# A change to a kernel

A Trainium2 kernel in raw Bass. Each change is traced through the code before it is run; then its result is given, and at the end why.

## The inputs

The reference program's inputs, by name, type and shape:

~~~text
x: float32 [512, 512]
src: int32 [16896]
dst: int32 [16896]
edge_type_2: int32 [16896]
L0_gnn_Wq: float32 [512, 512]
L0_gnn_bq: float32 [512]
L0_gnn_Wk: float32 [512, 512]
L0_gnn_bk: float32 [512]
L0_gnn_Wv: float32 [512, 512]
L0_gnn_bv: float32 [512]
L0_gnn_Wo: float32 [512, 512]
L0_gnn_bo: float32 [512]
L0_gnn_W1: float32 [512, 1024]
L0_gnn_b1: float32 [1024]
L0_gnn_W2: float32 [1024, 512]
L0_gnn_b2: float32 [512]
L0_gnn_g1: float32 [512]
L0_gnn_be1: float32 [512]
L0_gnn_g2: float32 [512]
L0_gnn_be2: float32 [512]
L1_gnn_lin_W: float32 [512, 512]
L1_gnn_lin_b: float32 [512]
L1_gnn_lin_a: float32 [512]
L1_gnn_conv_W1: float32 [2, 512, 512]
L1_gnn_conv_b1: float32 [2, 512]
L1_gnn_conv_a: float32 [2]
L1_gnn_conv_W2: float32 [2, 512, 512]
L1_gnn_conv_b2: float32 [2, 512]
L1_gnn_bn_gamma: float32 [2, 512]
L1_gnn_bn_beta: float32 [2, 512]
L2_gnn_W: float32 [512, 512]
L2_gnn_b: float32 [512]
L3_gnn_basis1: float32 [30, 512, 512]
L3_gnn_att1: float32 [2, 30]
L3_gnn_gate_w1: float32 [2, 512, 1]
L3_gnn_root1: float32 [512, 512]
L3_gnn_bias1: float32 [512]
L3_gnn_basis2: float32 [30, 512, 512]
L3_gnn_att2: float32 [2, 30]
L3_gnn_gate_w2: float32 [2, 512, 1]
L3_gnn_root2: float32 [512, 512]
L3_gnn_bias2: float32 [512]
~~~

## The kernel

This version passes the check below. Parts that the changes do not touch are left out, as marked.

~~~python
from contextlib import ExitStack
import concourse.bass as bass
import numpy as np
from concourse import mybir
F32 = mybir.dt.float32
F32R = mybir.dt.float32r
BF16 = mybir.dt.bfloat16
F16 = mybir.dt.float16
I32 = mybir.dt.int32
ALU = mybir.AluOpType
ACT = mybir.ActivationFunctionType
P = 128
N = 512
D = 512
C = D // P
HEADS = 8
HD = D // HEADS
EDGES = 16896
ECH = EDGES // P
LN_EPS = 1e-5
FIELDS = 2 * C
FBITS = 3
UNIT_BITS = FBITS * (FIELDS - 1)
TOO_MANY = 1.0e6
HOT = 16
FIRST_TILE, TILE_EVERY = 2, 10
TILE_LAG = 8
def act_hots(n):
    return n // 5 * 3 + (0, 0, 1, 1, 2)[n % 5]
def on_act(n):
    return act_hots(n + 1) > act_hots(n)
assert EDGES % P == 0 and FBITS * FIELDS <= 24
BASES = 30
RELS = 2
KB = C * BASES
Q = RELS * C
COLT = 4
UNITS = P // COLT
BATCH = 4
BATCHES = UNITS // BATCH
EARLY_UNITS = 8
WEIGHTS = ("q", "k", "v", "o", "f1a", "f1b", "f2a", "f2b", "lin",
           "c1_0", "c2_0", "c1_1", "c2_1", "gcn", "root1", "root2")
PLACE = {"q": 0, "k": 1, "v": 2, "o": 3, "f1a": "hT", "f1b": "hT", "f2a": "hT", "f2b": 0, "lin": 1,
         "c1_0": "hT", "c2_0": "hT", "c1_1": "hT", "c2_1": "hT", "gcn": "hT", "root1": 2, "root2": 3}
PARTS = {"f1a": (0, "k_psum", C), "f1b": (1, "o_psum", C), "lin": (1, "ff1_psum", 2 * C),
         "c1_0": (0, "ff2_psum", C), "c2_0": (1, "lin_psum", C), "c1_1": (0, "c1_0_psum", C),
         "c2_1": (1, "c2_0_psum", C), "gcn": (0, "c1_1_psum", C)}
IN_PARTS = tuple(PARTS)
LAST_READ = {"f1a": ("v_psum", C), "f1b": ("weight_parts", C), "f2a": ("weight_parts", 2 * C),
# ... lines 51 to 54 left out
T_ORDER = ("h1T", "hT2", "agg0", "agg1", "agg2")
ROWS = ("bv", "bo", "g1", "be1", "b2", "g2", "be2", "lin_b", "lin_a", "gcn_b", "bias1", "bias2")
RSLOTS = 5
COLS = {}
# ... lines 59 to 61 left out
NCOLS = sum(n for _, n in COLS.values())
def build(nc, x, src, dst, etype, weights, rows, cols, alphas, att, basis, scratch, out):
    with ExitStack() as ctx:
        def sb(name, shape, dt=F32):
            return ctx.enter_context(nc.sbuf_tensor(name, shape, dt))
        names = {}
        def sem(name):
            if name not in names:
                names[name] = ctx.enter_context(nc.semaphore(name))
            return names[name]
        bank = [ctx.enter_context(nc.psum_tensor(f"bank{i}", [P, N], F32)) for i in range(8)]
        def places(first, then):
            with ExitStack() as early:
                a = [early.enter_context(nc.sbuf_tensor(*t)) for t in first]
            return a + [ctx.enter_context(nc.sbuf_tensor(*t)) for t in then]
        xr = sb("xr", [P, C, D])
        hr = sb("hr", [P, C, D])
        hT = sb("hT", [P, C, D])
# ... lines 80 to 118 left out
        gate = sb("gate", [P, 2, C, RELS])
# ... lines 120 to 129 left out
        def col(name, i=0, n=1):
            at = COLS[name][0]
            return colsb[:, at + i:at + i + n]
        def row(name):
            return rring[:, ROWS.index(name) % RSLOTS, :]
        def weight(name):
            slot = PLACE[name]
            return hT[:, :, :] if slot == "hT" else (wring01, wring23)[slot // 2][:, slot % 2, :, :]
        def weight_parts(name):
            return ((w0_hi, w0_lo), (w1_hi, w1_lo))[PARTS[name][0]]
        def need_row(eng, name):
            i = ROWS.index(name)
            eng.wait_ge(sem(f"row_slot{i % RSLOTS}_loaded"), 16 * (i // RSLOTS + 1))
        def need_weight(eng, name):
            place = [w for w in WEIGHTS if PLACE[w] == PLACE[name]]
            eng.wait_ge(sem(f"weight_{PLACE[name]}_loaded"), 16 * (place.index(name) + 1))
        def st(use, c, a, b=None):
            return stat[:, use, c, a:(a + 1 if b is None else b)]
        def norms(use, c):
            return 2 * C + 2 * c + use - 1 if use in (2, 3) else use * C + c + 1
        def blk(t, c):
            return slice(c * t, (c + 1) * t)
        with nc.Block() as block:
# ... lines 153 to 186 left out
            def _(pool):
# ... lines 188 to 201 left out
                def load_weight(name):
                    i = WEIGHTS.index(name)
                    last, tiles = LAST_READ[name]
                    pool.wait_ge(sem(last), tiles)
                    pool.dma_start(weight(name), weights[i]).then_inc(sem(f"weight_{PLACE[name]}_loaded"), 16)
                def load_row(name, last):
                    i = ROWS.index(name)
                    pool.wait_ge(sem(last), C)
                    pool.dma_start(row(name), rows[i, :].partition_broadcast(P)).then_inc(
                        sem(f"row_slot{i % RSLOTS}_loaded"), 16)
                def load_w(layer):
                    for par in range(2):
                        pool.wait_ge(sem(f"w_stored{par}"), (layer + 1) * (BATCHES // 2) * COLT * 16)
                    if layer:
                        pool.wait_ge(sem("w_lo"), RELS)
                    else:
                        pool.wait_ge(sem("gcn_psum"), C)
                    pool.dma_start(qkw[:, :, :], scratch[layer]).then_inc(sem("w_loaded"), 16)
# ... lines 220 to 236 left out
            def _(act):
                def root(use, c):
                    act.wait_ge(sem("var_inverse"), norms(use, c))
                    act.activation(st(use, c, 9), st(use, c, 8), ACT.Sqrt).then_inc(sem("rstd"), 1)
                def relu_norm(use, c, done):
                    root(use, c)
                    act.wait_ge(sem(f"nbias{use}"), c + 1)
                    act.activation(hr[:, c, :], xr[:, c, :], ACT.Relu, scale=st(use, c, 9),
                                   bias=st(use, c, 10)).then_inc(sem(done), 1)
                def turn(done, dest, c):
                    act.wait_ge(sem(done + "_psum"), c + 1)
                    act.copy(dest[:, :, blk(P, c)],
                             bank[4 + c % 2][:, :].rearrange("p (f n) -> p f n", f=C)).then_inc(
                                 sem("T_hi" if done in T_ORDER else done), 1)
                def split_weight(name):
                    need_weight(act, name)
                    act.wait_ge(sem(PARTS[name][1]), PARTS[name][2])
                    if name == "c1_0":
                        act.wait_ge(sem("weight_parts"), 3 * C)
                    for k in range(C):
                        act.copy(weight_parts(name)[0][:, k, :], weight(name)[:, k, :]).then_inc(
                            sem("weight_hi"), 1)
                def take(done, dest, c, bias=0.0, func=ACT.Identity, b=None):
                    act.wait_ge(sem(done + "_psum"), c + 1)
                    act.activation(dest, bank[c % C][:, :], func, bias=bias).then_inc(
                        sem("T_hi" if done in T_ORDER else b or done), 1)
                unit = iter(range(2 * UNITS))
                def stage_units(n):
                    for u in (next(unit) for _ in range(n)):
                        b = u // BATCH
                        act.wait_ge(sem("basis_used"), u + 1)
                        if b >= 2 and u % BATCH == 0:
                            act.wait_ge(sem(f"w_stored{b % 2}"), (b // 2) * COLT * 16)
                        act.copy(stage[:, b % 2, u % BATCH, :], bank[6 + u % 2][:, :]).then_inc(
                            sem("stage_ready"), 1)
                def qk_take(t):
                    which, c = divmod(t, C)
                    if which == 0:
                        act.wait_ge(sem("bq8"), 1)
                        act.wait_ge(sem("q_psum"), c + 1)
                        act.activation(qT[:, c, :], bank[c][:, :], ACT.Identity, scale=HD ** -0.5,
                                       bias=bq8[:, c:c + 1]).then_inc(sem("q"), 1)
                    else:
                        take("k", kT[:, c, :], c, col("bk", c))
                def distances(i):
                    n = my_chunks[i]
                    if i >= 2:
                        act.wait_ge(sem("act_hot_ready"), i - 1)
                    act.activation(distance[:, i % 2, :], iota[:, 0:P], ACT.Abs, scale=-1.0,
                                   bias=dst_lo[:, n:n + 1]).then_inc(sem("distance"), 1)
                my_chunks = [n for n in range(ECH) if on_act(n)]
                for c in range(C):
                    root(0, c)
                for c in range(C):
                    act.wait_ge(sem("nbias0"), c + 1)
# ... lines 292 to 296 left out
                for c in range(C):
                    turn("hT0", hT, c)
                for n in range(ECH):
                    if on_act(n):
# ... lines 301 to 306 left out
                        act.activation(hot_d[:, n % HOT, :], distance[:, i % 2, :], ACT.Relu,
                                       scale=minus_w[:, n:n + 1], bias=weight_f[:, n:n + 1]).then_inc(
                                           sem("act_hot_ready"), 1)
                    t, at = divmod(n - FIRST_TILE - TILE_LAG, TILE_EVERY)
                    if at == 0 and 0 <= t < 2 * C:
                        if t == 0:
                            act.wait_ge(sem("cols_loaded"), 32)
                        qk_take(t)
                stage_units(4)
                act.wait_ge(sem("digits"), C)
                act.activation(cnt[:, 0, :, :], digits[:, 0:C, :], ACT.Copy,
                               accum_out=tally[:, 0:1]).then_inc(sem("counts0"), 1)
                stage_units(EARLY_UNITS - 4)
                for it in range(2 * C):
                    for half in range(2):
                        act.wait_ge(sem("centred"), 2 * it + half + 1)
                        sc = s01[:, (it % 2) * C + 2 * half:(it % 2) * C + 2 * half + 2, :]
                        act.activation(sc, sc, ACT.Exp).then_inc(sem("exped"), 1)
                    stage_units(BATCH)
                    if it == 0:
                        split_weight("f1a")
                stage_units(2)
                act.wait_ge(sem("pv_used"), 2 * C)
                for c in range(C):
                    act.copy(s0[:, c, :], bank[c][:, :]).then_inc(sem("ao"), 1)
                root(1, 0)
                root(1, 1)
                turn("adjT", adjT, 0)
                turn("adjT", adjT, 1)
                root(1, 2)
                turn("adjT", adjT, 2)
                turn("adjT", adjT, 3)
                root(1, 3)
                stage_units(2)
                for c in range(C):
                    turn("h1T", hT_hi, c)
                split_weight("f1b")
                for t in range(2 * C):
                    take("ff1", s01[:, t, :], t, col("b1", t), ACT.Relu)
                split_weight("lin")
                for c in range(C):
                    if c == C - 1:
                        turn("hT2", hT_hi, 0)
                        turn("hT2", hT_hi, 1)
                    root(2, c)
                    if c == C - 1:
                        turn("hT2", hT_hi, 2)
                    relu_norm(3, c, "h2")
                turn("hT2", hT_hi, 3)
                split_weight("c1_0")
                def batch_norm(l, c):
                    act.wait_ge(sem(f"bnb{l}"), c + 1)
                    act.activation(s1[:, c, :], s1[:, c, :], ACT.Relu, scale=st(4 + l, c, 10),
                                   bias=st(4 + l, c, 11)).then_inc(sem(f"bn{l}"), 1)
                def x3_hi(c):
                    act.wait_ge(sem("x3_psum"), c + 1)
                    act.copy(x_hi[:, :, blk(P, c)],
                             bank[4 + c % 2][:, :].rearrange("p (f n) -> p f n", f=C)).then_inc(sem("x3_hi"), 1)
                for c in range(C):
# ... lines 366 to 368 left out
                for l in range(2):
                    for c in range(C):
                        take(f"c1_{l}", s0[:, c, :], c, col("c1b", l * C + c), b=f"c1_{l}_sum")
                    split_weight("gcn" if l else "c1_1")
                    take(f"c2_{l}", s1[:, 0, :], 0, col("c2b", l * C))
                    take(f"c2_{l}", s1[:, 1, :], 1, col("c2b", l * C + 1))
                    root(4 + l, 0)
                    root(4 + l, 1)
                    take(f"c2_{l}", s1[:, 2, :], 2, col("c2b", l * C + 2))
                    batch_norm(l, 0)
                    root(4 + l, 2)
                    batch_norm(l, 1)
                    take(f"c2_{l}", s1[:, 3, :], 3, col("c2b", l * C + 3))
                    if l == 0:
                        batch_norm(0, 2)
                        root(4, 3)
                        x3_hi(0)
                        x3_hi(1)
                        batch_norm(0, 3)
                        stage_units(2)
                        take("agg1", hT_hi[:, 0, :], 0)
                        x3_hi(2)
                        take("agg1", hT_hi[:, 1, :], 1)
                        x3_hi(3)
                        take("agg1", hT_hi[:, 2, :], 2)
                        take("agg1", hT_hi[:, 3, :], 3)
                        split_weight("c2_1")
                        stage_units(2)
                    else:
                        batch_norm(1, 2)
                        root(5, 3)
                        stage_units(1)
                        batch_norm(1, 3)
                        stage_units(5)
                act.wait_ge(sem("deg"), 1)
                act.activation(gcn_s[:, :, 2], gcn_s[:, :, 1], ACT.Sqrt).then_inc(sem("dinv"), 1)
                root(6, 0)
                for c in range(C):
                    if c + 1 < C:
                        root(6, c + 1)
                    act.wait_ge(sem("gcn_nb"), c + 1)
                    act.activation(hr[:, c, :], xr[:, c, :], ACT.Relu, scale=gcn_s[:, c, 3:4],
                                   bias=gcn_s[:, c, 4:5]).then_inc(sem("h_gcn"), 1)
                    act.wait_ge(sem("h_gcn"), c + 1)
                    act.copy(x_hi[:, c, :], hr[:, c, :]).then_inc(sem("h_gcn_hi"), 1)
                    if c == 0:
                        stage_units(2)
                for c in range(C):
                    take("agg2", hT_hi[:, c, :], c)
                stage_units(2)
                def gates(layer, c):
                    act.wait_ge(sem("gates_psum"), layer * C + c + 1)
                    act.activation(gate[:, layer, c, :], bank[4 + c % 2][:, 0:RELS], ACT.Sigmoid).then_inc(
                        sem("sigmoid"), 1)
                def gated(layer, c):
                    act.wait_ge(sem("sigmoid"), layer * C + c + 1)
                    for rel, g in enumerate((gated0_hi, gated1_hi)):
                        act.activation(g[:, c, :], hr[:, c, :], ACT.Copy,
                                       scale=gate[:, layer, c, rel:rel + 1]).then_inc(sem("gated_hi"), 1)
                def G_hi(layer, rel):
                    for c in range(C):
                        act.wait_ge(sem(f"G{rel}_psum"), layer * C + c + 1)
                        act.copy((G0_hi, G1_hi)[rel][:, c, :], bank[rel * C + c][:, :]).then_inc(sem("G_hi"), 1)
                def split_w(layer, rel):
                    if layer:
                        act.wait_ge(sem("rel_psum"), C)
                    else:
                        act.wait_ge(sem("basis_used"), 2 * UNITS)
                    act.wait_ge(sem("w_loaded"), 16 * (layer + 1))
                    act.copy(w_hi[:, blk(C, rel), :], qkw[:, blk(C, rel), :]).then_inc(sem("w_hi"), 1)
                act.wait_ge(sem("weight_parts"), len(IN_PARTS) * C)
                def relu7(c):
                    act.wait_ge(sem("nbias7"), c + 1)
                    act.activation(hr[:, c, :], xr[:, c, :], ACT.Relu, scale=st(7, c, 9),
                                   bias=st(7, c, 10)).then_inc(sem("h_rel0"), 1)
                root(7, 0)
                root(7, 1)
                relu7(0)
                turn("relT0", hT, 0)
                root(7, 2)
                relu7(1)
                stage_units(2)
                turn("relT0", hT, 1)
                root(7, 3)
                relu7(2)
                gates(0, 0)
                gates(0, 1)
                gated(0, 0)
                relu7(3)
                gated(0, 1)
                stage_units(2)
                turn("relT0", hT, 2)
                turn("relT0", hT, 3)
                stage_units(2)
                gates(0, 2)
                gates(0, 3)
                gated(0, 2)
                gated(0, 3)
                split_w(0, 0)
                G_hi(0, 0)
                split_w(0, 1)
                act.wait_ge(sem("w_stored0"), (BATCHES // 2) * 2 * COLT * 16)
                act.wait_ge(sem("w_stored1"), (BATCHES // 2) * 2 * COLT * 16)
                G_hi(0, 1)
                for c in range(C):
                    turn("relT1", hT, c)
                    gates(1, c)
                    gated(1, c)
                split_w(1, 0)
                G_hi(1, 0)
                split_w(1, 1)
                G_hi(1, 1)
            @block.vector
            def _(dve):
                steps = [0]
                def step(ins):
                    steps[0] += 1
                    ins.then_inc(sem("dve_step"), 1)
                    return steps[0]
                def after(n):
                    dve.wait_ge(sem("dve_step"), n)
                dve.wait_ge(sem("edges_loaded"), 48)
                dve.tensor_copy(src_f, edge_i[:, 0, :]).then_inc(sem("edge_step"), 1)
                dve.tensor_scalar(dst_part[:, 0, :], edge_i[:, 1, :], P - 1, None, ALU.bitwise_and).then_inc(
                    sem("edge_step"), 1)
                dve.tensor_scalar(dst_part[:, 1, :], edge_i[:, 1, :], P.bit_length() - 1, None,
                                  ALU.logical_shift_right).then_inc(sem("edge_step"), 1)
                dve.tensor_scalar(rel1, edge_i[:, 2, :], 0.0, None, ALU.not_equal).then_inc(sem("edge_step"), 1)
                dve.wait_ge(sem("edge_step"), 4)
                dve.tensor_copy(dst_lo, dst_part[:, 0, :]).then_inc(sem("edge_step"), 1)
                dve.scalar_tensor_tensor(field, rel1, float(C), dst_part[:, 1, :], ALU.mult, ALU.add).then_inc(
                    sem("edge_step"), 1)
                dve.wait_ge(sem("edge_step"), 6)
                dve.tensor_scalar(edge_w[:, :], field, -FBITS * 2.0 ** 23, 127 * 2.0 ** 23, ALU.mult,
                                  ALU.add).then_inc(sem("edge_step"), 1)
                dve.wait_ge(sem("edge_step"), 7)
                dve.tensor_scalar(minus_w[:, :], weight_f, -1.0, None, ALU.mult).then_inc(sem("edge_step"), 1)
                dve.wait_ge(sem("iota"), 1)
                def one_hots(n):
                    if n >= HOT:
                        dve.wait_ge(sem("hot_used"), n - HOT + 1)
                    if not on_act(n):
                        dve.tensor_scalar(hot_d[:, n % HOT, :], iota[:, 0:P], dst_lo[:, n:n + 1],
                                          weight_f[:, n:n + 1], ALU.is_equal, ALU.mult).then_inc(
                                              sem("hot_ready"), 1)
                    dve.tensor_scalar(hot_s[:, n % HOT, :], iota[:, :], src_f[:, n:n + 1], None,
                                      ALU.is_equal).then_inc(sem("hot_ready"), 1)
                def norm_stats(use, t, c, width=1):
                    dve.bn_stats(st(use, c, 0, 6), t).then_inc(sem("dve_step"), 1)
                    steps[0] += 1
                    after(steps[0])
                    after(step(dve.bn_aggr(st(use, c, 6, 8), st(use, c, 0, 6))))
                    after(step(dve.tensor_scalar(st(use, c, 7), st(use, c, 7), LN_EPS, None, ALU.add)))
                    dve.reciprocal(st(use, c, 8), st(use, c, 7)).then_inc(sem("var_inverse"), 1)
                def nbias(use, c):
                    dve.wait_ge(sem("rstd"), norms(use, c))
                    dve.tensor_scalar(st(use, c, 10), st(use, c, 6), st(use, c, 9), -1.0, ALU.mult,
                                      ALU.mult).then_inc(sem(f"nbias{use}"), 1)
                def take_v(c):
                    if c == 0:
                        need_row(dve, "bv")
                    dve.wait_ge(sem("v_psum"), c + 1)
                    dve.tensor_tensor(vr[:, c, :], bank[c][:, :], row("bv"), ALU.add).then_inc(sem("v"), 1)
# ... lines 532 to 536 left out
                dve.wait_ge(sem("cols_loaded"), 32)
                dve.tensor_scalar(bq8[:, :], col("bq", 0, C), HD ** -0.5, None, ALU.mult).then_inc(sem("bq8"), 1)
                for n in range(ECH):
                    one_hots(n)
                    t, at = divmod(n - FIRST_TILE - TILE_LAG, TILE_EVERY)
                    if at == 0 and 2 * C <= t < 3 * C:
                        take_v(t - 2 * C)
                for t in range(max(2 * C, (ECH - 1 - FIRST_TILE - TILE_LAG) // TILE_EVERY + 1), 3 * C):
                    take_v(t - 2 * C)
                dve.wait_ge(sem("hot_used"), ECH)
                dve.tensor_scalar(packed, bank[7][:, :], 2.0 ** UNIT_BITS, None, ALU.mult).then_inc(
                    sem("packed"), 1)
                dve.reduce_max(tally[:, 2:3], bank[7][:, :], axis=mybir.AxisListType.X).then_inc(sem("packed"), 1)
# ... lines 550 to 563 left out
                dve.wait_ge(sem("tally_sum"), 1)
                dve.tensor_scalar(flag[:, :], bank[6][0:1, 0:1], float(EDGES), None, ALU.is_equal).then_inc(
                    sem("flag"), 1)
                dve.wait_ge(sem("flag"), 1)
                fits = dve.value_load(flag[0:1, 0:1])
                with dve.If(fits < 1):
# ... lines 570 to 572 left out
                    dve.tensor_copy(dst_f, edge_i[:, 1, :]).then_inc(sem("slow_step"), 1)
                    for r in range(RELS):
                        dve.tensor_scalar(rel_f, rel1, float(r), None, ALU.is_equal).then_inc(sem("slow_step"), 1)
                        dve.wait_ge(sem("slow_step"), r + 2)
                        with dve.Fori(0, ECH) as n:
                            dve.wait_ge(sem("slow_used"), n + (r * (ECH + 1) + 1))
                            dve.tensor_scalar(slow_d, iota[:, :], dst_f[:, bass.ds(n, 1)], None,
                                              ALU.is_equal).then_inc(sem("slow_hot"), 1)
                            dve.tensor_scalar(slow_s, iota[:, :], src_f[:, bass.ds(n, 1)],
# ... lines 582 to 584 left out
                        for c in range(C):
                            dve.tensor_copy(cnt[:, r, c, :], bank[c][:, :]).then_inc(sem("slow_copied"), 1)
                    dve.wait_ge(sem("slow_copied"), RELS * C)
                for c in range(C):
                    dve.tensor_tensor(mask[:, c, :], cnt[:, 0, c, :], cnt[:, 1, c, :], ALU.logical_or).then_inc(
                        sem("mask"), 1)
                NH = N // 2
                tmp = softmax_tmp
                def scores_of(it):
                    return s01[:, (it % 2) * C:(it % 2 + 1) * C, :].rearrange("p c (a n) -> p (c a) n", a=2)
                def take_scores(it, half):
                    half_n, m = divmod(it, C)
                    if it >= 2 and half == 0:
                        dve.wait_ge(sem("pv_used"), it - 1)
                    if it < C:
                        dve.wait_ge(sem("mask"), m + 1)
                    for q in range(2 * half, 2 * half + 2):
                        h0 = 4 * (q // 2) + q % 2
                        dve.wait_ge(sem("scores_psum"), it * 4 + q + 1)
                        dve.tensor_tensor(scores_of(it)[:, h0:h0 + 3:2, :],
                                          bank[4 + q % 2][:, :].rearrange("p (a n) -> p a n", a=2),
                                          mask[:, m, blk(NH, half_n)].unsqueeze(1).to_broadcast([P, 2, NH]),
                                          ALU.mult).then_inc(sem("scores"), 1)
                def split_weight(name, ks=range(C)):
                    hi, lo = weight_parts(name)
                    i = IN_PARTS.index(name)
                    for k in ks:
                        dve.wait_ge(sem("weight_hi"), i * C + k + 1)
                        dve.tensor_tensor(lo[:, k, :], weight(name)[:, k, :], hi[:, k, :].bitcast(F32),
                                          ALU.subtract).then_inc(sem("weight_parts"), 1)
                def T_lo(done, c):
                    dve.wait_ge(sem("T_hi"), T_ORDER.index(done) * C + c + 1)
                    if done in ("h1T", "hT2"):
                        dve.tensor_tensor(hT_lo[:, :, blk(P, c)],
                                          bank[4 + c % 2][:, :].rearrange("p (f n) -> p f n", f=C),
                                          hT_hi[:, :, blk(P, c)].bitcast(F32), ALU.subtract).then_inc(sem(done), 1)
                    else:
                        at = C + c if done == "agg0" else c
                        dve.tensor_tensor(hT_lo[:, c, :], bank[at][:, :], hT_hi[:, c, :].bitcast(F32),
                                          ALU.subtract).then_inc(sem(done), 1)
                take_scores(0, 0)
# ... lines 626 to 651 left out
                def affine_norm(use, t, c, g, be, dest, done):
                    dve.wait_ge(sem("var_inverse"), norms(use, c))
                    after(step(dve.scalar_tensor_tensor(t, t, st(use, c, 6), row(g), ALU.subtract, ALU.mult)))
                    dve.wait_ge(sem("rstd"), norms(use, c))
                    dve.scalar_tensor_tensor(dest, t, st(use, c, 9), be, ALU.mult, ALU.add).then_inc(sem(done), 1)
# ... lines 657 to 691 left out
                def split(x, c, done):
                    after(step(dve.tensor_copy(x_hi[:, c, :], x[:, c, :])))
                    dve.tensor_tensor(x_lo[:, c, :], x[:, c, :], x_hi[:, c, :].bitcast(F32),
                                      ALU.subtract).then_inc(sem(done), 1)
# ... lines 696 to 725 left out
                def batch_scale(l, c):
                    dve.wait_ge(sem("rstd"), norms(4 + l, c))
                    after(step(dve.tensor_scalar(st(4 + l, c, 10), st(4 + l, c, 9), col("gam", l * C + c), None,
                                                 ALU.mult)))
                    after(step(dve.tensor_scalar(st(4 + l, c, 11), st(4 + l, c, 6), st(4 + l, c, 10), -1.0,
                                                 ALU.mult, ALU.mult)))
                    dve.tensor_scalar(st(4 + l, c, 11), st(4 + l, c, 11), col("bet", l * C + c), None,
                                      ALU.add).then_inc(sem(f"bnb{l}"), 1)
                def x3_lo(c):
                    dve.wait_ge(sem("x3_hi"), c + 1)
                    dve.tensor_tensor(x_lo[:, :, blk(P, c)], bank[4 + c % 2][:, :].rearrange("p (f n) -> p f n", f=C),
                                      x_hi[:, :, blk(P, c)].bitcast(F32), ALU.subtract).then_inc(sem("x3"), 1)
                for l in range(2):
                    for c in range(C):
# ... lines 740 to 764 left out
                for c in range(C + 2):
                    if c < C:
                        dve.wait_ge(sem("x4_psum"), c + 1)
                        dve.tensor_tensor(xr[:, c, :], xr[:, c, :], bank[4 + c % 2][:, :], ALU.add).then_inc(
                            sem("x5"), 1)
                        dve.wait_ge(sem("x5"), c + 1)
                        norm_stats(6, xr[:, c, :], c)
                    if 1 <= c <= C:
# ... lines 773 to 801 left out
                def gated_lo(layer, c):
                    for rel, (hi, lo) in enumerate(((gated0_hi, gated0_lo), (gated1_hi, gated1_lo))):
                        dve.wait_ge(sem("gated_hi"), (layer * C + c) * RELS + rel + 1)
                        dve.scalar_tensor_tensor(lo[:, c, :], hr[:, c, :], gate[:, layer, c, rel:rel + 1],
                                                 hi[:, c, :].bitcast(F32), ALU.mult, ALU.subtract).then_inc(
                                                     sem(f"gated{rel}"), 1)
                def G_lo(layer, rel):
                    hi, lo = ((G0_hi, G0_lo), (G1_hi, G1_lo))[rel]
                    for c in range(C):
                        dve.wait_ge(sem("G_hi"), (layer * RELS + rel) * C + c + 1)
                        dve.tensor_tensor(lo[:, c, :], bank[rel * C + c][:, :], hi[:, c, :].bitcast(F32),
                                          ALU.subtract).then_inc(sem(f"G{rel}"), 1)
                def split_w(layer, rel):
                    dve.wait_ge(sem("w_hi"), layer * RELS + rel + 1)
                    dve.tensor_tensor(w_lo[:, blk(C, rel), :], qkw[:, blk(C, rel), :],
                                      w_hi[:, blk(C, rel), :].bitcast(F32), ALU.subtract).then_inc(
                                          sem("w_lo"), 1)
                dve.wait_ge(sem("gcn_psum"), C)
# ... lines 820 to 826 left out
                for c in range(C):
                    dve.wait_ge(sem("h_rel0"), c + 1)
                    dve.tensor_tensor(xr[:, c, :], xr[:, c, :], row("bias2"), ALU.add).then_inc(
                        sem("x_plus_bias2"), 1)
# ... lines 831 to 833 left out
                for c in range(C):
                    dve.wait_ge(sem("rel_psum"), c + 1)
                    after(step(dve.tensor_tensor(hr[:, c, :], bank[c][:, :], row("bias1"), ALU.add)))
                    dve.tensor_scalar(hr[:, c, :], hr[:, c, :], 0.0, None, ALU.max).then_inc(sem("rel0_out"), 1)
                    if c:
                        gated_lo(1, c - 1)
# ... lines 840 to 852 left out
            def _(pe):
                def turn(src, c, ready, done, free=None):
                    pe.wait_ge(sem(ready), c + 1)
                    if c >= 2:
                        pe.wait_ge(sem(done), c - 1)
                    elif free:
                        pe.wait_ge(sem(free), C)
                    for f in range(C):
                        mm = pe.transpose(bank[4 + c % 2][:, blk(P, f)], src[:, c, blk(P, f)], ident[:, :])
                    mm.then_inc(sem(done + "_psum"), 1)
                unit = iter(range(2 * UNITS))
                def units(n):
                    for u in (next(unit) for _ in range(n)):
                        if u == 0:
                            pe.wait_ge(sem("att_loaded"), 16 * 2 * Q)
                        if u == 1:
                            pe.wait_ge(sem("packed"), 2)
                        if u >= 2:
                            pe.wait_ge(sem("stage_ready"), u - 1)
                        pe.wait_ge(sem(f"basis{u % BATCH}_loaded"), 16 * (u // BATCH + 1))
                        for j in range(COLT):
                            mm = pe.matmul(bank[6 + u % 2][32 * j:32 * j + 32, :], attw[0:KB, u // UNITS, :],
                                           bring[0:KB, u % BATCH, j, :], start=True, stop=True,
                                           tile_position=(0, 32 * j))
                        mm.then_inc(sem("basis_used"), 1)
                IN_PAIRS = [(c, k) for k in range(C) for c in (0, 1)] + [(c, k) for c in (2, 3) for k in range(C)]
                BY_TILE = [(c, k) for c in range(C) for k in range(C)]
                ALL_BANKS = [(c, k) for k in range(C) for c in range(C)]
                def products(lhs, rhs, ready, done, order=IN_PAIRS, kn=C, cs=range(C), t0=0):
                    seen = 0
                    for c, k in order:
                        if c not in cs:
                            continue
                        need = max(k, c) + 1
                        if ready and need > seen:
                            pe.wait_ge(sem(ready), need + t0)
                            seen = need
                        mm = pe.matmul(bank[c][:, :], lhs(k, c), rhs(k, c), start=(k == 0), stop=(k == kn - 1))
                        if k == kn - 1:
                            mm.then_inc(sem(done), 1)
                def parts_tile(a, b, c, k, kc, t_major):
                    for i, j in ((0, 0), (0, 1), (1, 0)):
                        lhs, rhs = (b[j], a[i]) if t_major else (a[i], b[j])
                        mm = pe.matmul(bank[c][:, :], lhs[:, k, blk(P, kc)], rhs[:, k, :],
                                       start=(k == 0 and i == j), stop=(k == C - 1 and i == 1))
                    return mm
                def need_parts(wname):
                    pe.wait_ge(sem("weight_parts"), (IN_PARTS.index(wname) + 1) * C)
                def parts_stage(wname, x, ready, done, order=None, t_major=True):
                    need_parts(wname)
                    seen = 0
                    for c, k in order or IN_PAIRS:
                        need = max(k, c) + 1
                        if ready and need > seen:
                            pe.wait_ge(sem(ready), need)
                            seen = need
                        mm = parts_tile(x, weight_parts(wname), c, k, c, t_major)
                        if k == C - 1:
                            mm.then_inc(sem(done), 1)
                def stage_row(wname, lhs, ready, done, **kw):
                    need_weight(pe, wname)
                    w = weight(wname)
                    products(lambda k, c: lhs[:, k, blk(P, c)], lambda k, c: w[:, k, :], ready, done, **kw)
                hT_parts, x_parts = (hT_hi, hT_lo), (x_hi, x_lo)
                def aggregate(ready, done, order=IN_PAIRS, cs=range(C), first_bank=0):
                    def both(dt, counts):
                        seen = 0
                        for c, k in order:
# ... lines 921 to 926 left out
                            for i, x in enumerate((x_hi, x_lo)):
                                mm = pe.matmul(bank[first_bank + c][:, :], x[:, k, blk(P, c)].bitcast(dt), counts[:, k, :],
                                               start=(k == 0 and i == 0), stop=(k == C - 1 and i == 1))
                            if k == C - 1:
                                mm.then_inc(sem(done), 1)
# ... lines 932 to 935 left out
                def count(n):
                    pe.wait_ge(sem("hot_ready"), 2 * (n + 1) - act_hots(n + 1))
                    if on_act(n):
                        pe.wait_ge(sem("act_hot_ready"), act_hots(n + 1))
                    pe.matmul(bank[7][:, :], hot_d[:, n % HOT, :], hot_s[:, n % HOT, :], start=(n == 0),
                              stop=(n == ECH - 1)).then_inc(sem("hot_used"), 1)
                def qkv_tile(t):
                    which, c = divmod(t, C)
                    w = weight("qkv"[which])
                    if c == 0:
                        need_weight(pe, "qkv"[which])
                    if which:
                        pe.wait_ge(sem("qkv"[which - 1]), c + 1)
                    for k in range(C):
                        a, b = ((w[:, k, blk(P, c)], hT[:, k, :]) if which < 2 else
                                (hT[:, k, blk(P, c)], w[:, k, :]))
                        mm = pe.matmul(bank[c][:, :], a, b, start=(k == 0), stop=(k == C - 1))
                    mm.then_inc(sem("qkv"[which] + "_psum"), 1)
                first, every = FIRST_TILE, TILE_EVERY
                pe.wait_ge(sem("ident"), 1)
                for c in range(C):
                    turn(hr, c, "h0", "hT0")
                for n in range(ECH):
                    count(n)
                    if n == first:
                        pe.wait_ge(sem("hT0"), C)
                    if n >= first and (n - first) % every == 0 and (n - first) // every < 3 * C:
                        qkv_tile((n - first) // every)
                for t in range((ECH - 1 - first) // every + 1, 3 * C):
                    qkv_tile(t)
                pe.wait_ge(sem("ones"), 1)
                units(4)
                pe.wait_ge(sem("tally"), 1)
                pe.wait_ge(sem("stage_ready"), 4)
# ... lines 970 to 973 left out
                with pe.If(fits < 1):
# ... lines 975 to 977 left out
                    pe.wait_ge(sem("zeros"), 1)
                    for r in range(RELS):
                        if r:
                            pe.wait_ge(sem("slow_copied"), C)
# ... lines 982 to 984 left out
                        with pe.Fori(0, ECH) as n:
                            pe.wait_ge(sem("slow_hot"), n * 2 + (2 * ECH * r + 2))
                            for c in range(C):
                                mm = pe.matmul(bank[c][:, :], slow_d[:, blk(P, c)], slow_s, start=False, stop=False)
                            mm.then_inc(sem("slow_used"), 1)
                        for c in range(C):
# ... lines 991 to 993 left out
                NH = N // 2
                pe.wait_ge(sem("k"), C)
                pe.wait_ge(sem("cols_loaded"), 32)
                def scores(it):
                    half_n, m = divmod(it, C)
                    for q in range(4):
                        h0 = 4 * (q // 2) + q % 2
                        at = HD * (q % 2)
                        if it or q >= 2:
                            pe.wait_ge(sem("scores"), it * 4 + q - 1)
                        for a in range(2):
                            t = (h0 + 2 * a) // 2
                            mm = pe.matmul(bank[4 + q % 2][:, blk(NH, a)], kT[at:at + HD, t, blk(P, m)],
                                           qT[at:at + HD, t, blk(NH, half_n)], start=True, stop=True)
                        mm.then_inc(sem("scores_psum"), 1)
                scores(0)
                units(EARLY_UNITS - 4)
                for it in range(2 * C):
                    if it + 1 < 2 * C:
                        scores(it + 1)
                    units(BATCH)
                    if it == 2 * C - 1:
                        units(2)
                    half_n, m = divmod(it, C)
                    sc = s01[:, (it % 2) * C:(it % 2 + 1) * C, :].rearrange("p c (a n) -> p (c a) n", a=2)
                    pe.wait_ge(sem("probs"), it + 1)
                    for h in range(HEADS):
                        at = HD * (h % 2)
                        mm = pe.matmul(bank[h // 2][at:at + HD, blk(NH, half_n)], vr[:, m, blk(HD, h)],
                                       sc[:, h, :], start=(m == 0), stop=(m == C - 1), skip_group_check=True)
                    mm.then_inc(sem("pv_used"), 1)
                stage_row("o", s0, "ao", "o_psum")
                for c in range(C):
                    turn(qT, c, "adj", "adjT")
                units(2)
                for c in range(C):
                    turn(vr, c, "h1", "h1T", "adjT")
                pe.wait_ge(sem("h1T"), C)
                parts_stage("f1a", hT_parts, None, "ff1_psum", order=BY_TILE)
                parts_stage("f1b", hT_parts, "ff1", "ff1_psum", order=BY_TILE)
                need_weight(pe, "f2a")
                need_weight(pe, "f2b")
                w_a, w_b = weight("f2a"), weight("f2b")
                for c in range(C):
                    if c == C - 1:
                        turn(hr, 0, "h2", "hT2", "h1T")
                        turn(hr, 1, "h2", "hT2", "h1T")
                    for k in range(2 * C):
                        pe.wait_ge(sem("ff1"), max(k + 1, C + c + 1))
                        mm = pe.matmul(bank[c][:, :], s01[:, k, blk(P, c)], (w_a if k < C else w_b)[:, k % C, :],
                                       start=(k == 0), stop=(k == 2 * C - 1))
                    mm.then_inc(sem("ff2_psum"), 1)
                need_parts("lin")
                def lin_tile(c):
                    pe.wait_ge(sem("hT2"), c + 1)
                    pe.wait_ge(sem("x1"), c + 1)
                    for k in range(C):
                        mm = parts_tile(hT_parts, weight_parts("lin"), c, k, c, False)
                    mm.then_inc(sem("lin_psum"), 1)
                lin_tile(0)
                turn(hr, 2, "h2", "hT2")
                lin_tile(1)
                turn(hr, 3, "h2", "hT2")
                lin_tile(2)
                lin_tile(3)
                pe.wait_ge(sem("adjT_r"), C)
                pe.wait_ge(sem("stage_ready"), EARLY_UNITS + 2 * C * BATCH + 4)
                aggregate("x2", "agg0_psum", order=ALL_BANKS, first_bank=C)
                parts_stage("c1_0", hT_parts, "agg0", "c1_0_psum")
                parts_stage("c2_0", x_parts, "c1_0", "c2_0_psum")
                def aggregate_column(c):
                    pe.wait_ge(sem("x3"), c + 1)
                    aggregate(None, "agg1_psum", order=BY_TILE, cs=(c,))
                turn(s1, 0, "bn0", "x3", "hT2")
                turn(s1, 1, "bn0", "x3", "hT2")
                units(2)
                aggregate_column(0)
                turn(s1, 2, "bn0", "x3")
                aggregate_column(1)
                turn(s1, 3, "bn0", "x3")
                aggregate_column(2)
                aggregate_column(3)
                units(2)
                parts_stage("c1_1", hT_parts, "agg1", "c1_1_psum")
                parts_stage("c2_1", x_parts, "c1_1", "c2_1_psum")
                units(4)
                pe.wait_ge(sem("bn1"), C)
                pe.wait_ge(sem("x3"), C)
                for c in range(C):
                    if c >= 2:
                        pe.wait_ge(sem("x5"), c - 1)
                    for f in range(C):
                        mm = pe.transpose(bank[4 + c % 2][:, blk(P, f)], s1[:, f, blk(P, c)], ident[:, :])
                    mm.then_inc(sem("x4_psum"), 1)
                    if c == 1:
                        units(2)
                units(2)
                aggregate("h_gcn_parts", "agg2_psum", order=ALL_BANKS)
                units(2)
                parts_stage("gcn", hT_parts, "agg2", "gcn_psum", t_major=False)
                def gates(layer, c):
                    pe.wait_ge(sem(f"relT{layer}"), c + 1)
                    for k in range(C):
                        mm = pe.matmul(bank[4 + c % 2][:, 0:RELS], hT[:, k, blk(P, c)],
                                       col(f"gw{layer + 1}", k * RELS, RELS), start=(k == 0), stop=(k == C - 1))
                    mm.then_inc(sem("gates_psum"), 1)
                def G(layer, rel, ks):
                    parts = ((gated0_hi, gated0_lo), (gated1_hi, gated1_lo))[rel]
                    def rounds(dt, counts):
                        for k in ks:
                            pe.wait_ge(sem(f"gated{rel}"), layer * C + k + 1)
                            for f in range(C):
                                if k == 0 and layer and not rel:
                                    pe.wait_ge(sem("rel0_out"), f + 1)
                                for i, g in enumerate(parts):
                                    mm = pe.matmul(bank[rel * C + f][:, :], g[:, k, blk(P, f)].bitcast(dt),
                                                   counts[:, k, :], start=(k == 0 and i == 0),
                                                   stop=(k == C - 1 and i == 1))
                                if k == C - 1:
                                    mm.then_inc(sem(f"G{rel}_psum"), 1)
                    with pe.If(fits < 1):
                        rounds(F32, cnt[:, rel, :, :])
                    with pe.Else():
                        pe.wait_ge(sem("cnt_r"), RELS)
                        rounds(F32R, cnt_r[rel])
                def rel_tile(layer, c):
                    w = weight(f"root{layer + 1}")
                    pe.wait_ge(sem("G0"), layer * C + c + 1)
                    for k in range(C):
                        pe.matmul(bank[c][:, :], hT[:, k, blk(P, c)], w[:, k, :], start=(k == 0), stop=False)
                    if c == 0:
                        pe.wait_ge(sem("w_lo"), RELS * (layer + 1))
                        pe.wait_ge(sem("G1"), (layer + 1) * C)
                    for rel, (g_hi, g_lo) in enumerate(((G0_hi, G0_lo), (G1_hi, G1_lo))):
                        for k in range(C):
                            for a, b in ((g_hi, w_hi), (g_hi, w_lo), (g_lo, w_hi)):
                                mm = pe.matmul(bank[c][:, :], a[:, k, blk(P, c)], b[:, rel * C + k, :],
                                               start=False, stop=(rel == 1 and k == C - 1 and a is g_lo))
                    mm.then_inc(sem("rel_psum"), 1)
                def turn_rel(layer, ready, c, free):
                    if c >= 2:
                        pe.wait_ge(sem("sigmoid"), layer * C + c - 1)
                    turn(hr, c, ready, f"relT{layer}", free)
                turn_rel(0, "h_rel0", 0, "x5")
                units(2)
                turn_rel(0, "h_rel0", 1, "x5")
                gates(0, 0)
                gates(0, 1)
                units(2)
                turn_rel(0, "h_rel0", 2, None)
                turn_rel(0, "h_rel0", 3, None)
                units(2)
                gates(0, 2)
                gates(0, 3)
                pe.wait_ge(sem("stage_ready"), 2 * UNITS)
                G(0, 0, range(C))
                G(0, 1, range(C))
                need_weight(pe, "root1")
                rel_tile(0, 0)
                rel_tile(0, 1)
                for c in range(C - 1):
                    turn_rel(1, "rel0_out", c, "G1")
                    gates(1, c)
                    if c + 2 < C:
                        rel_tile(0, c + 2)
                G(1, 0, (0,))
                turn_rel(1, "rel0_out", C - 1, None)
                gates(1, C - 1)
                G(1, 0, range(1, C))
                G(1, 1, range(C))
                need_weight(pe, "root2")
                for c in range(C):
                    rel_tile(1, c)
def _chunked(w):
    return np.ascontiguousarray(w.reshape(C, P, -1).transpose(1, 0, 2))
def kernel(**inputs):
    import concourse.bacc as bacc
    from concourse.bass_utils import run_bass_kernel_spmd
    i = {k: np.asarray(v) for k, v in inputs.items()}
    edge = {k: np.ascontiguousarray(i[k].reshape(ECH, P).T) for k in ("src", "dst", "edge_type_2")}
    w1, w2 = i["L0_gnn_W1"], i["L0_gnn_W2"]
    conv1, conv2 = i["L1_gnn_conv_W1"], i["L1_gnn_conv_W2"]
    weights = np.stack([_chunked(w) for w in (
        i["L0_gnn_Wq"], i["L0_gnn_Wk"], i["L0_gnn_Wv"], i["L0_gnn_Wo"], w1[:, :D], w1[:, D:], w2[:D], w2[D:],
        i["L1_gnn_lin_W"].T, conv1[0].T, conv2[0].T, conv1[1].T, conv2[1].T,
        i["L2_gnn_W"], i["L3_gnn_root1"], i["L3_gnn_root2"])])
    rows = np.stack([i[k] for k in (
        "L0_gnn_bv", "L0_gnn_bo", "L0_gnn_g1", "L0_gnn_be1", "L0_gnn_b2", "L0_gnn_g2", "L0_gnn_be2",
        "L1_gnn_lin_b", "L1_gnn_lin_a", "L2_gnn_b", "L3_gnn_bias1", "L3_gnn_bias2")])
    cols = np.concatenate([i[k].reshape(-1, P).T for k in (
        "L0_gnn_bq", "L0_gnn_bk", "L0_gnn_b1", "L1_gnn_conv_b1", "L1_gnn_conv_b2", "L1_gnn_bn_gamma",
        "L1_gnn_bn_beta")] + [
            i[k][:, :, 0].reshape(RELS, C, P).transpose(2, 1, 0).reshape(P, -1)
            for k in ("L3_gnn_gate_w1", "L3_gnn_gate_w2")], axis=1)
    basis = np.concatenate([
        i[k].reshape(BASES, C, COLT, UNITS, D).transpose(3, 1, 0, 2, 4).reshape(UNITS, KB, COLT, D)
        for k in ("L3_gnn_basis1", "L3_gnn_basis2")])
    att = np.stack([i["L3_gnn_att1"], i["L3_gnn_att2"]])
    arrays = {"x": _chunked(i["x"]), "src": edge["src"], "dst": edge["dst"], "etype": edge["edge_type_2"],
              "weights": weights, "rows": rows, "cols": cols, "alphas": i["L1_gnn_conv_a"], "att": att,
              "basis": basis}
    arrays = {k: np.ascontiguousarray(a) for k, a in arrays.items()}
    nc = bacc.Bacc("TRN2", target_bir_lowering=False, num_devices=1)
    args = [nc.dram_tensor(f"in_{k}", a.shape, mybir.dt.from_np(a.dtype), kind="ExternalInput").ap()
            for k, a in arrays.items()]
    scratch = nc.dram_tensor("w_scratch", (2, P, Q, D), F32, kind="Internal").ap()
    out = nc.dram_tensor("out_0", (P, C, D), F32, kind="ExternalOutput").ap()
# ... lines 1201 to 1204 left out
~~~

## The check

Each version is built for the chip and then run in the instruction-level simulator with its race detector on. The run must end, and the outputs must be finite and agree with the reference within bounds. A version can fail by a data race, a semaphore race, a deadlock, NaN or inf, wrong values, a read of memory that it has not written, or a refusal by the build. The simulator fills memory that was never written with NaN and refuses most reads of bytes that still belong to an earlier tile. The race detector takes semaphore waits and drains, with what follows from them, as order. Queue order serves between TensorE's matmuls and transposes, except in the row-tile case below; on another engine it does not order a compute instruction's write after an earlier compute instruction's read, whatever the distance. It also counts as data races, when nothing orders them, two engines on one PSUM bank and 32-partition quadrant, reads included; two matmuls from different row tiles of one tiling mode into one bank and quadrant; and two Pool instructions in which different Q7 cores both read or both write the same 16 partitions, the cores being counted from each operand's start partition. A wait on an engine's compute instruction covers its earlier compute instructions. Most reads of SBUF or PSUM bytes last written under another tensor's name are refused, padding included.

## Change 1, to the kernel above

~~~diff
--- before.py
+++ after.py
@@ -418,7 +418,8 @@
                 stage_units(2)
                 def gates(layer, c):
                     act.wait_ge(sem("gates_psum"), layer * C + c + 1)
-                    act.activation(gate[:, layer, c, :], bank[4 + c % 2][:, 0:RELS], ACT.Sigmoid).then_inc(
+                    at = 6 + c % 2 if layer else c
+                    act.activation(gate[:, layer, c, :], bank[at][:, 0:RELS], ACT.Sigmoid).then_inc(
                         sem("sigmoid"), 1)
                 def gated(layer, c):
                     act.wait_ge(sem("sigmoid"), layer * C + c + 1)
@@ -441,29 +442,23 @@
                     act.wait_ge(sem("nbias7"), c + 1)
                     act.activation(hr[:, c, :], xr[:, c, :], ACT.Relu, scale=st(7, c, 9),
                                    bias=st(7, c, 10)).then_inc(sem("h_rel0"), 1)
-                root(7, 0)
-                root(7, 1)
-                relu7(0)
-                turn("relT0", hT, 0)
-                root(7, 2)
-                relu7(1)
-                stage_units(2)
-                turn("relT0", hT, 1)
+                for c in range(C - 1):
+                    root(7, c)
+                    relu7(c)
+                    turn("relT0", hT, c)
+                    if c < 2:
+                        stage_units(2)
                 root(7, 3)
-                relu7(2)
-                gates(0, 0)
-                gates(0, 1)
+                for c in range(C - 1):
+                    gates(0, c)
+                relu7(3)
                 gated(0, 0)
-                relu7(3)
+                turn("relT0", hT, 3)
                 gated(0, 1)
-                stage_units(2)
-                turn("relT0", hT, 2)
-                turn("relT0", hT, 3)
-                stage_units(2)
-                gates(0, 2)
                 gates(0, 3)
                 gated(0, 2)
                 gated(0, 3)
+                stage_units(2)
                 split_w(0, 0)
                 G_hi(0, 0)
                 split_w(0, 1)
@@ -1093,8 +1088,11 @@
                 parts_stage("gcn", hT_parts, "agg2", "gcn_psum", t_major=False)
                 def gates(layer, c):
                     pe.wait_ge(sem(f"relT{layer}"), c + 1)
+                    at = 6 + c % 2 if layer else c
+                    if layer and c >= 2:
+                        pe.wait_ge(sem("sigmoid"), C + c - 1)
                     for k in range(C):
-                        mm = pe.matmul(bank[4 + c % 2][:, 0:RELS], hT[:, k, blk(P, c)],
+                        mm = pe.matmul(bank[at][:, 0:RELS], hT[:, k, blk(P, c)],
                                        col(f"gw{layer + 1}", k * RELS, RELS), start=(k == 0), stop=(k == C - 1))
                     mm.then_inc(sem("gates_psum"), 1)
                 def G(layer, rel, ks):
@@ -1131,22 +1129,15 @@
                                                start=False, stop=(rel == 1 and k == C - 1 and a is g_lo))
                     mm.then_inc(sem("rel_psum"), 1)
                 def turn_rel(layer, ready, c, free):
-                    if c >= 2:
-                        pe.wait_ge(sem("sigmoid"), layer * C + c - 1)
                     turn(hr, c, ready, f"relT{layer}", free)
-                turn_rel(0, "h_rel0", 0, "x5")
-                units(2)
-                turn_rel(0, "h_rel0", 1, "x5")
-                gates(0, 0)
-                gates(0, 1)
-                units(2)
-                turn_rel(0, "h_rel0", 2, None)
-                turn_rel(0, "h_rel0", 3, None)
-                units(2)
-                gates(0, 2)
-                gates(0, 3)
+                for c in range(C):
+                    turn_rel(0, "h_rel0", c, "x5")
+                    if c < C - 1:
+                        units(2)
+                    gates(0, c)
+                pe.wait_ge(sem("sigmoid"), C)
+                G(0, 0, range(C))
                 pe.wait_ge(sem("stage_ready"), 2 * UNITS)
-                G(0, 0, range(C))
                 G(0, 1, range(C))
                 need_weight(pe, "root1")
                 rel_tile(0, 0)
~~~

### Trace

1. The hunks, in order.
 - ACT `gates`: the read moves from `bank[4 + c % 2]` to `bank[c]` for layer 0 and `bank[6 + c % 2]` for layer 1.
 - ACT layer-0 body: a `root, relu7, turn` loop for c = 0..2 with two `stage_units(2)`. Then come `root(7,3)`, three gates, `relu7(3)`, the gated copies around `turn` 3 and `gates(0,3)`, and a last `stage_units(2)`.
 - PE `gates`: the same bank choice, plus a `sigmoid` wait for layer 1 with c >= 2.
 - PE `turn_rel`: its `sigmoid` wait goes.
 - PE layer-0 body: a loop of turn, units and gates, then a wait for `sigmoid` C. `G(0, 0, range(C))` moves ahead of the `stage_ready` wait.

2. Unit counts. PE before this body: 4 + 4 + 32 + 2 + 2 + 2 + 2 + 4 + 2 + 2 + 2 = 58. Three `units(2)` give 64 = 2*UNITS. ACT before this body: 4 + 4 + 32 + 2 + 2 + 4 + 6 + 2 + 2 = 58, and three `stage_units(2)` give 64. Neither iterator runs out.

3. Can the two queues block each other in the loop?
 - c = 0: ACT `relu7(0)` raises `h_rel0` to 1. PE transposes into bank 4 and runs units 58 and 59, which need `stage_ready` 57 and 58, already met. ACT turns (`relT0` = 1) and stages to 60. PE `gates(0,0)` needs `relT0` 1.
 - c = 1: ACT `relu7(1)` depends only on DVE statistics. PE turns into bank 5 and runs units 60 and 61, needing 59 and 60. ACT turns and stages to 62.
 - c = 2: PE needs `h_rel0` 3 and `relT0` 1. Units 62 and 63 need `stage_ready` 61 and 62, both available. `gates(0,2)` needs `relT0` 3, given by ACT's `turn` for c = 2.
 - c = 3: ACT waits for `gates_psum` 1, 2 and 3, all raised before PE asks for `h_rel0` 4. Then `relu7(3)` releases PE's turn 3, ACT `turn` 3 raises `relT0` to 4, PE runs `gates(0,3)`, and ACT reads it.
 PE's `sigmoid` 4 follows, and ACT's final staging needs `basis_used` 64, which came before `gates(0,2)`. No cycle appears.

4. Does `root` then `relu7`, without a second root ahead, starve DVE? `nbias(7, c)` waits for `rstd` of 28 + c + 1, which is `root(7,c)` itself. For c = 0 that is 29, and the next root is not required. Where DVE interleaves `norm_stats(7, ...)` lies in lines 773 to 801, left out. The printed helper `norm_stats` waits for no ACT increment. The printed waits therefore leave no loop.

5. Layer-0 gates in banks 0 to 3: who still reads them? The gcn stage filled them, and DVE takes the result (reading lines left out). `gates(0,c)` waits for `relT0` c + 1, which follows `h_rel0` c + 1, which follows `nbias7` c + 1. `nbias(7,c)` uses statistics of tile c, and a DVE wait covers its earlier instructions, so the evacuation that produced tile c is behind it. For c = 0, DVE may still be reading a later bank, but PE touches only bank 0. The Trainium skill's PSUM page says collisions are per bank and quadrant, so a different bank is safe. The printed chain closes this.

6. Gate reads against `G(0,0)`. G starts new groups in banks 0 to 3. `pe.wait_ge(sem("sigmoid"), C)` comes first, and the count reaches 4 only after all four ACT reads. Two columns written earlier in the bank do no harm, since `start=(k == 0 and i == 0)` on each f reopens the group and clears the bits.

7. `G(0,1)` writes banks 4 to 7. Banks 4 and 5 were last read by ACT's turns, and PE saw `relT0` 4 in `gates(0,3)`. Banks 6 and 7 were last read by staging of units 62 and 63. The `stage_ready` wait of 64 remains in front of `G(0,1)`. Moving `G(0,0)` ahead of it exposes only banks 0 to 3, which staging never reads.

8. The removed `sigmoid` wait in `turn_rel`. It guarded gate columns in banks 4 and 5, and those banks no longer hold gates. The transpose overwrite is guarded by `pe.wait_ge(sem(done), c - 1)`: for c = 2, `relT0` 1 (bank 4 read); for c = 3, `relT0` 2 (bank 5 read). For c < 2 `free` is `x5` at 4, after DVE's reads of the x4 transposes; passing it for c >= 2 is ignored by the `elif`.

9. Layer-1 gates in banks 6 and 7.
 - c = 0, 1: the old contents are G1 tiles 2 and 3, read by ACT `G_hi` and DVE `G_lo`. `turn_rel(1, ..., "G1")` waits for `G1` 4 before `gates(1,0)`, and `G_lo` waited for `G_hi`. Both readers are done.
 - c = 2: waits for `sigmoid` 4 + 1 = 5, the read of `gates(1,0)` from bank 6.
 - c = 3: waits for 6, the read from bank 7.
 ACT reaches these reads before its turns 2 and 3, so nothing blocks.

10. Is `G(1,1)` ordered after the last two gate reads in banks 6 and 7? There is no direct wait. `G(1, 0, range(1, C))` waits for `gated0` 8 at k = 3. DVE raised it after `gated_hi` from ACT's `gated(1,3)`, which waited for `sigmoid` 8. Every read is complete before `G(1,1)`. Banks 4 and 5 are closed by `relT1` 4 in `gates(1,3)`.

11. SBUF order on ACT, where queue order alone does not cover a dependency. `gated(0,c)` reads `hr[:, c, :]` from `relu7(c)`. ACT's own wait for `relT0_psum` c + 1 follows PE's `h_rel0` c + 1, and each `turn` c precedes `gated(0,c)`. For c = 3, turn 3 stands before it. `relu7` reads `st(7,c,9)`; `nbias7` comes after `rstd`. `gated` waits for its own `sigmoid` count: 1, 2, 3, 4 in order.

12. Buffers that may share space (`gated*`, `bring`, `stage`) are allocated in lines left out. `gated(0,0)` now follows `gates(0,2)`, hence all 64 units on PE, later than before. `gated(0,2)` and `gated(0,3)` precede the final staging, where formerly they followed it. Only `stage` or banks 6 and 7 could care. `gated(0,0)` already ran with staging outstanding, and the explicit `w_stored` waits remain before `G_hi(0,1)`. The printed lines give no conflict, though the allocation itself is unseen.

13. Semaphores and legality. `sigmoid`, `gates_psum` and `relT0` each still have one incrementing engine in order. The gate matmul writes two fp32 columns in one bank with full 128-row operands, so no row tiling arises. ACT reads PSUM, which the Trainium skill allows.

14. Weighing: no fault was found. The riskiest new access is the layer-1 gates in banks 6 and 7 ahead of `G(1,1)`, closed through `pe.wait_ge(sem(f"gated{rel}"), layer * C + k + 1)`. Next is gates in banks 0 to 3 after gcn, closed through `h_rel0`. What remains is the unseen DVE and allocation lines. The forecast is a pass.

Verdict before the run: it passes the check (chance of passing: 91 in 100).

### Result

The version passed the check.

## Why change 1 passed

A near version failed with a data race:

~~~text
PsumBankConflict: PSUM bank conflict (core 0): Activation READ(bank3) and the earlier PE WRITE(bank3) both use PSUM bank 3, partitions 0-31, and nothing orders them: the earlier instruction is PE instruction #1237 and engine Activation is only synchronized with PE instructions through #1221.
Prior Instruction I-4854 :  PE Matmult out=[dt.float32@bank3_set:[[512, 128], [1, 512]]] in=[dt.float32r@w0_hi_set+512:[[2048, 128], [1, 512]], dt.float32r@gated0_lo_set+896:[[2048, 128], [1, 128]]] start_tensor_calc=False stop_tensor_calc=False tile_size=(128, 128) tile_position=(0, 0) 
[cut]
~~~

From that version to this one:

~~~diff
--- before.py
+++ after.py
@@ -1136,4 +1136,5 @@
                         units(2)
                     gates(0, c)
+                pe.wait_ge(sem("sigmoid"), C)
                 G(0, 0, range(C))
                 pe.wait_ge(sem("stage_ready"), 2 * UNITS)
~~~

The change moves the layer-0 gate results to `bank[c]`, banks 0 to 3, which are the banks that `G(0, 0, range(C))` writes next. ACT reads them in `gates(0, c)`. What keeps that read ahead of G's writes is `pe.wait_ge(sem("sigmoid"), C)` on PE, placed just before `G(0, 0, range(C))`: the count reaches 4 only when all four layer-0 sigmoid reads are complete.

The near version lacks only that line. Its message reports Activation reading bank 3 against an earlier PE matmul into bank 3 whose operand is `gated0_lo`, which fits a `G(0, 0)` matmul with f = 3. The read is likely that of `gates(0, 3)`. Without the wait, `rounds` waits for `gated0` k + 1. At k = 0 that needs only `gated(0, 0)`, which ACT issues before `gates(0, 3)`, so G may write bank 3 while its gate columns are still to be read.

The rule is in the check's statement and the PSUM page: two engines on one bank and quadrant must be ordered, reads included. The page adds that the chip does not arbitrate such a collision.

The layer-1 gates in banks 6 and 7 are held by the `sigmoid` wait for c >= 2 and, ahead of `G(1, 1)`, by the `gated0` chain.

The trace in hindsight. Step 6 decided it: it named the `sigmoid` wait of 4 as what separates ACT's four gate reads from G in banks 0 to 3, and the near version's run confirms that. The last step, however, ranked the layer-1 gates as riskiest and omitted this wait. The unit counts recount to 58 before the body and 64 after it on both engines, and the layer-1 waits to 5 and 6. The pass settles, for the simulator, the doubts resting on left-out lines: the interleaving of `norm_stats` in step 4, DVE's reads of banks 0 to 3 after the gcn stage in step 5, and the shared allocations in step 12.

To carry over. When a small PSUM result moves into banks that a later matmul group reuses, check that the group's first write to each bank waits for the other engine's last read there; a wait for the first input tile may cover only the earlier reads.
